# Transformer decoder block: causal attention, cross attention, quantized gated feed-forward

A Trainium2 kernel in Tile, and a series of changes to it. Each change is traced through the code, then its result is given.

Eight 128-row blocks of `xr` stay in SBUF while the loop over `steps` runs causal attention for eight groups of four heads, each product built on TensorE from high and low `F32R` parts made by `split`. Weights arrive by `nc.sync` DMA through the `raw` tag of `rawp`, and the 4-bit feed-forward weights are unpacked into `n8` between attention steps. In the last group `rawp`, `wvp` and `wkp` give way to `xa`, and `x0`, `xA`, `xB`, `xC` and `h3_load` run cross attention and the next layernorm beside the remaining self attention. A sorted list of `events` then interleaves the gate, up and down `Chain` objects over rotating PSUM banks. Tile orders the engines from the tracked reads and writes, and slot and bank counts decide what may be live together.

## The inputs

The reference program's inputs, by name, type and shape:

~~~text
x: float32 [8, 128, 512]
ctx_4096: float32 [8, 128, 512]
L0_attn_w_q: float32 [512, 4096]
L0_attn_w_k: float32 [512, 1024]
L0_attn_w_v: float32 [512, 1024]
L0_attn_w_o: float32 [4096, 512]
L0_ffn_gate_qweight: int32 [64, 1376]
L0_ffn_gate_scales: float16 [4, 1376]
L0_ffn_gate_zeros: int32 [4, 172]
L0_ffn_up_qweight: int32 [64, 1376]
L0_ffn_up_scales: float16 [4, 1376]
L0_ffn_up_zeros: int32 [4, 172]
L0_ffn_down_qweight: int32 [172, 512]
L0_ffn_down_scales: float16 [11, 512]
L0_ffn_down_zeros: int32 [11, 64]
~~~

## The kernel

This version passes the check below.

~~~python
from contextlib import ExitStack
import concourse.bass as bass
import concourse.tile as tile
from concourse import mybir
from concourse.masks import make_identity
from concourse._compat import with_exitstack
F32 = mybir.dt.float32
F32R = mybir.dt.float32r
F16 = mybir.dt.float16
BF16 = mybir.dt.bfloat16
I32 = mybir.dt.int32
I8 = mybir.dt.int8
AF = mybir.ActivationFunctionType
ALU = mybir.AluOpType
PSUM = bass.MemoryType.PSUM
P = 128
B = 8
H = 512
KT = 4
NG = 8
GH = 4
NH = 32
HB = 4
TH = 512
INTER = 1376
NFT = 11
EPS = 1e-5
SCALE = 128 ** -0.5
BIG = 3.0e38
NEG = -1.0e37
TINY = 1.0e-20
WARM = 14
@with_exitstack
def tile_decoder(
    ctx: ExitStack,
    tc: tile.TileContext,
    x: bass.AP,
    cx: bass.AP,
    wq: bass.AP,
    wk: bass.AP,
    wv: bass.AP,
    wo: bass.AP,
    gq: bass.AP,
    gs: bass.AP,
    gz: bass.AP,
    uq: bass.AP,
    us: bass.AP,
    uz: bass.AP,
    dq: bass.AP,
    dsc: bass.AP,
    dz: bass.AP,
    out: bass.AP,
):
    nc = tc.nc
    def pool(name, bufs=1, **kw):
        return tc.alloc_tile_pool(name=name, bufs=bufs, **kw)
    const = pool("const")
    xres = pool("xres")
    small = pool("small", 4)
    nqp = pool("nq")
    ident = const.tile([P, P], F32, name="ident")
    make_identity(nc, ident)
    mask = const.tile([P, P], F32, name="mask")
    nc.gpsimd.memset(mask, 0.0)
    nc.gpsimd.affine_select(
        mask, mask, [[-1, P]], ALU.is_ge, NEG, base=0, channel_multiplier=1
    )
    mhalf = const.tile([P, 1], F32, name="mhalf")
    nc.vector.memset(mhalf, -0.5)
    sh = const.tile([P, 1], I32, name="sh")
    nc.gpsimd.iota(sh, [[0, 1]], base=0, channel_multiplier=1)
    nc.vector.tensor_scalar(sh, sh, 7, 2, ALU.bitwise_and, ALU.logical_shift_left)
    xr = [xres.tile([P, H], F32, name=f"xr{b}", tag=f"xr{b}") for b in range(B)]
    def split(hi, lo, src, lo_eng=None):
        nc.scalar.copy(hi, src)
        (lo_eng or nc.vector).tensor_tensor(lo, src, hi.bitcast(F32), ALU.subtract)
    def mm3(ps, parts, start=True, stop=True):
        n = len(parts)
        for i, (lh, ll, rh, rl) in enumerate(parts):
            nc.tensor.matmul(ps, lh, rh, start=start and i == 0, stop=False)
            nc.tensor.matmul(ps, lh, rl, start=False, stop=False)
            nc.tensor.matmul(ps, ll, rh, start=False, stop=stop and i == n - 1)
    def layernorm(dst, src, by_act=False):
        st = small.tile([P, 6], F32, name="st", tag="st")
        mv = small.tile([P, 2], F32, name="mv", tag="mv")
        nc.vector.bn_stats(st, src)
        nc.vector.bn_aggr(mv, st)
        rs = small.tile([P, 1], F32, name="rs", tag="rs")
        nc.vector.tensor_scalar(rs, mv[:, 1:2], EPS, None, ALU.add)
        rstd = small.tile([P, 1], F32, name="rstd", tag="rstd")
        nc.gpsimd.tensor_tensor(rstd, rs, mhalf, ALU.pow)
        if by_act:
            nmr = small.tile([P, 1], F32, name="nmr", tag="nmr")
            nc.vector.tensor_scalar(nmr, mv[:, 0:1], rstd, -1.0, ALU.mult, ALU.mult)
            nc.scalar.activation(dst, src, AF.Identity, bias=nmr, scale=rstd)
        else:
            nc.vector.tensor_scalar(dst, src, mv[:, 0:1], rstd, ALU.subtract, ALU.mult)
    psum = pool("psum", space=PSUM)
    BANKS = {"j": 2, "s": 2, "t": 1, "a": 1, "o": 2}
    def bank(tag, shape, name):
        return psum.tile(shape, F32, name=name, tag=tag, bufs=BANKS[tag])
    work = pool("work", 2)
    vp = pool("v", 8)
    kp = pool("k", 2)
    wop = pool("wo", 5)
    qp = pool("q", 6)
    hp = pool("hT", side="right")
    wqp = pool("wq", 5, side="right")
    wkp = pool("wk", 1, side="right")
    wvp = pool("wv", 1, side="right")
    rawp = pool("raw", 4, side="right")
    hT = [
        [hp.tile([P, KT, TH], F32R, name=f"hT{p}{h}", tag=f"hT{p}{h}") for h in range(2)]
        for p in "hl"
    ]
    def prep(wpool, shape, src, name, lo_eng=None):
        raw = rawp.tile(shape, F32, name="raw", tag="raw")
        nc.sync.dma_start(raw, src)
        hi = wpool.tile(shape, F32R, name=name + "h", tag=name + "h")
        lo = wpool.tile(shape, F32R, name=name + "l", tag=name + "l")
        split(hi, lo, raw, lo_eng or nc.gpsimd)
        return hi, lo
    wq_t, wk_t, wv_t, wo_t = {}, {}, {}, {}
    q_t, k_t, v_t = {}, {}, {}
    def prep_wq(h, lo_eng=None):
        wq_t[h] = prep(
            wqp,
            [P, KT, P],
            wq[:, h * P : (h + 1) * P].rearrange("(kt p) d -> p kt d", p=P),
            "wq",
            lo_eng,
        )
    def prep_wk(g):
        wk_t[g] = prep(
            wkp,
            [P, KT, P],
            wk[:, g * P : (g + 1) * P].rearrange("(kt p) d -> p kt d", p=P),
            "wk",
        )
    def prep_wv(pr, i):
        wv_t[pr, i] = prep(
            wvp,
            [P, 2, 2 * P],
            wv[i * 2 * P : (i + 1) * 2 * P, pr * 2 * P : (pr + 1) * 2 * P].rearrange(
                "(kt p) d -> p kt d", p=P
            ),
            f"wv{i}",
        )
    def prep_wo(h):
        wo_t[h] = prep(wop, [P, H], wo[h * P : (h + 1) * P, :], "wo")
    def transpose4(src, tag):
        ps = bank(tag, [P, KT, P], "ps_x")
        for k in range(KT):
            nc.tensor.transpose(ps[:, k, :], src[:, k * P : (k + 1) * P], ident)
        return ps
    def load_h(b, tag="s", by_act=False):
        half, bb = divmod(b, HB)
        h1 = work.tile([P, H], F32, name="h1", tag=tag)
        layernorm(h1, xr[b], by_act)
        ps = transpose4(h1, "o")
        cs = slice(bb * P, (bb + 1) * P)
        split(hT[0][half][:, :, cs], hT[1][half][:, :, cs], ps)
    def proj(ps, w, half, cs):
        wh, wl = w
        mm3(
            ps,
            [
                (wh[:, k, :], wl[:, k, :], hT[0][half][:, k, cs], hT[1][half][:, k, cs])
                for k in range(KT)
            ],
        )
    def proj_q(g, half, j, pieces=(slice(0, TH),)):
        ps = bank("j", [P, TH], "ps_q")
        qh = qp.tile([P, TH], F32R, name="qh", tag="qh")
        ql = qp.tile([P, TH], F32R, name="ql", tag="ql")
        q_t[half, j] = qh, ql
        for cs in pieces:
            proj(ps[:, cs], wq_t[g * GH + j], half, cs)
            split(qh[:, cs], ql[:, cs], ps[:, cs])
            yield
    def proj_k(g, half, pieces=((0, HB),)):
        ps = bank("j", [P, HB, P], "ps_k")
        k2 = kp.tile([P, HB, 2, P], F32R, name="k2", tag="k2")
        k_t[half] = k2
        for b0, b1 in pieces:
            cs = slice(b0 * P, b1 * P)
            proj(ps[:, b0:b1, :].rearrange("p b t -> p (b t)"), wk_t[g], half, cs)
            split(k2[:, b0:b1, 0, :], k2[:, b0:b1, 1, :], ps[:, b0:b1, :])
            yield
    def proj_v(pr, b):
        half, bb = divmod(b, HB)
        cs = slice(bb * P, (bb + 1) * P)
        ps = bank("j", [P, 2 * P], "ps_v")
        parts = []
        for k in range(KT):
            wh, wl = wv_t[pr, k // 2]
            parts.append(
                (
                    hT[0][half][:, k, cs],
                    hT[1][half][:, k, cs],
                    wh[:, k % 2, :],
                    wl[:, k % 2, :],
                )
            )
        mm3(ps, parts)
        vh = vp.tile([P, 2 * P], F32R, name="vh", tag="vh")
        vl = vp.tile([P, 2 * P], F32R, name="vl", tag="vl")
        split(vh, vl, ps)
        v_t[pr, b] = vh, vl
    def softmax_rows(s, psums, nheads, masked):
        negm = small.tile([P, nheads], F32, name="negm", tag="negm")
        sums = small.tile([P, nheads], F32, name="sums", tag="sums")
        rec = small.tile([P, nheads], F32, name="rec", tag="rec")
        j = 0
        for ps in psums:
            n = ps.shape[1]
            if masked:
                nc.vector.tensor_tensor(
                    s[:, j : j + n, :],
                    ps[:, :, P : 2 * P],
                    mask.unsqueeze(1).to_broadcast([P, n, P]),
                    ALU.add,
                )
            else:
                nc.scalar.copy(s[:, j : j + n, :], ps[:, :, P : 2 * P])
            for i in range(n):
                nc.vector.tensor_tensor_reduce(
                    s[:, j + i, :],
                    ps[:, i, 0:P],
                    s[:, j + i, :],
                    -SCALE,
                    BIG,
                    ALU.add,
                    ALU.min,
                    negm[:, j + i : j + i + 1],
                )
            j += n
        for i in range(nheads):
            nc.scalar.activation(
                s[:, i, :],
                s[:, i, :],
                AF.Exp,
                bias=negm[:, i : i + 1],
                scale=-1.0,
                accum_out=sums[:, i : i + 1],
            )
        nc.vector.reciprocal(rec, sums)
        nc.vector.tensor_tensor(
            s, s, rec.unsqueeze(2).to_broadcast([P, nheads, P]), ALU.mult
        )
    def run(gen):
        for _ in gen:
            pass
    st_p = {}
    st_t = {}
    st_a = {}
    def att_s(g, b):
        half, bb = divmod(b, HB)
        k2 = k_t[half]
        cs = slice(bb * P, (bb + 1) * P)
        pss = []
        for jp in range(2):
            ps = bank("s", [P, 2, 2 * P], "ps_sc")
            for i in range(2):
                qh, ql = q_t[half, 2 * jp + i]
                rhs = k2[:, bb, :, :].rearrange("p a t -> p (a t)")
                nc.tensor.matmul(ps[:, i, :], qh[:, cs], rhs, start=True, stop=False)
                nc.tensor.matmul(ps[:, i, :], ql[:, cs], rhs, start=False, stop=True)
            pss.append(ps)
        s = work.tile([P, GH, P], F32, name="s", tag="s")
        softmax_rows(s, pss, GH, True)
        st_p[g, b] = s
    def att_t(g, b):
        pr = st_p.pop((g, b))
        ps = bank("t", [P, GH, P], "ps_pt")
        for j in range(GH):
            nc.tensor.transpose(ps[:, j, :], pr[:, j, :], ident)
        th = work.tile([P, GH * P], F32R, name="th", tag="th")
        tl = work.tile([P, GH * P], F32R, name="tl", tag="tl")
        split(th, tl, ps.rearrange("p a t -> p (a t)"))
        st_t[g, b] = th, tl
    def att_v(g, b):
        th, tl = st_t.pop((g, b))
        vh, vl = v_t[g // 2, b]
        cs = slice((g % 2) * P, (g % 2 + 1) * P)
        ps = bank("a", [P, GH * P], "ps_at")
        mm3(ps, [(vh[:, cs], vl[:, cs], th, tl)])
        ah = work.tile([P, GH * P], F32R, name="ah", tag="ah")
        al = work.tile([P, GH * P], F32R, name="al", tag="al")
        split(ah, al, ps)
        st_a[g, b] = ah, al
    def att_o(g, b):
        ah, al = st_a.pop((g, b))
        ps = bank("o", [P, H], "ps_o")
        parts = []
        for j in range(GH):
            wh, wl = wo_t[g * GH + j]
            js = slice(j * P, (j + 1) * P)
            parts.append((ah[:, js], al[:, js], wh, wl))
        mm3(ps, parts)
        nc.vector.tensor_tensor(xr[b], ps, xr[b], ALU.add)
    n8 = {
        "g": nqp.tile([P, KT, INTER], I8, name="n8g"),
        "u": nqp.tile([P, KT, INTER], I8, name="n8u"),
        "d": nqp.tile([P, NFT, H], I8, name="n8d"),
    }
    quant = {
        "g": (gq, gz, gs, KT, INTER),
        "u": (uq, uz, us, KT, INTER),
        "d": (dq, dz, dsc, NFT, H),
    }
    sT = {}
    rT = {}
    def col_scales(m):
        _, _, src, ngr, n = quant[m]
        nt = (n + P - 1) // P
        sT[m] = nqp.tile([P, nt, ngr], F32, name="sT" + m)
        nc.gpsimd.memset(sT[m], 1.0)
        for c0 in range(0, n, H):
            cw = min(n - c0, H)
            s16 = rawp.tile([P, 2 * H], F16, name="s16", tag="raw")
            nc.sync.dma_start(s16[:ngr, :cw], src[:, c0 : c0 + cw])
            s32 = rawp.tile([P, H], F32, name="s32", tag="raw")
            nc.vector.tensor_copy(s32[:ngr, :cw], s16[:ngr, :cw])
            for k in range(0, cw, P):
                w = min(P, cw - k)
                ps = bank("j", [P, 16], "ps_st")
                nc.tensor.transpose(ps[:w, :ngr], s32[:ngr, k : k + w], ident[:ngr, :ngr])
                nc.scalar.copy(sT[m][:w, (c0 + k) // P, :], ps[:w, :ngr])
        rT[m] = nqp.tile([P, nt, ngr], F32, name="rT" + m)
        nc.vector.tensor_scalar(rT[m], sT[m], 0.0, TINY, ALU.is_equal, ALU.mult)
        nc.vector.tensor_tensor(sT[m], sT[m], rT[m], ALU.add)
        nc.vector.reciprocal(rT[m], sT[m])
        nc.vector.tensor_tensor(
            rT[m][:, :, : ngr - 1], sT[m][:, :, : ngr - 1], rT[m][:, :, 1:], ALU.mult
        )
    def dequant(m, g, c0, c1):
        qsrc, zsrc, _, _, _ = quant[m]
        n = c1 - c0
        rows = min(16, qsrc.shape[0] - g * 16)
        p = rows * 8
        qr = rawp.tile([P, H], I32, name="qr", tag="raw")
        nc.sync.dma_start(
            qr[:p, :n],
            qsrc[g * 16 : g * 16 + rows, c0:c1]
            .rearrange("r n -> r () n")
            .to_broadcast([rows, 8, n]),
        )
        zw = rawp.tile([P, H // 8], I32, name="zw", tag="zw", bufs=2)
        nc.sync.dma_start(zw[:p, : n // 8], zsrc[g : g + 1, c0 // 8 : c1 // 8].to_broadcast([p, n // 8]))
        zi = rawp.tile([P, H // 8, 8], I32, name="zi", tag="zi", bufs=1)
        for e in range(8):
            nc.vector.tensor_scalar(
                zi[:p, : n // 8, e],
                zw[:p, : n // 8],
                4 * e,
                15,
                ALU.logical_shift_right,
                ALU.bitwise_and,
            )
        qi = rawp.tile([P, H], I32, name="qi", tag="qi", bufs=1)
        nc.vector.tensor_scalar(
            qi[:p, :n], qr[:p, :n], sh[:p], 15, ALU.logical_shift_right, ALU.bitwise_and
        )
        nc.vector.scalar_tensor_tensor(
            n8[m][:p, g, c0:c1],
            qi[:p, :n],
            -1.0,
            zi[:p, : n // 8, :].rearrange("p a e -> p (a e)"),
            ALU.add,
            ALU.subtract,
        )
    chunks = []
    for m in "gud":
        _, _, _, ngr, n = quant[m]
        for g in range(ngr):
            for c0 in range(0, n, H):
                chunks.append((m, g, c0, min(n, c0 + H)))
    warm = const.tile([P, TH], BF16, name="warm")
    nc.vector.memset(warm, 0.0)
    ps = bank("a", [P, TH], "ps_w")
    for _ in range(WARM):
        nc.tensor.matmul(ps, warm[:, :P], warm, start=True, stop=True)
    def load_x(b):
        nc.sync.dma_start(xr[b], x[b])
    load_x(0)
    load_x(1)
    prep_wk(0)
    load_x(2)
    load_x(3)
    prep_wq(0)
    kgen = proj_k(0, 0, ((0, 2), (2, 4)))
    qgen = proj_q(0, 0, 0, (slice(0, 2 * P), slice(2 * P, 4 * P)))
    load_h(0, "s", True)
    load_h(1, "th", True)
    next(kgen)
    next(qgen)
    prep_wq(1, nc.vector)
    load_h(2, "ah", True)
    load_h(3, "tl", True)
    next(kgen)
    next(qgen)
    prep_wq(2)
    prep_wq(3, nc.vector)
    prep_wv(0, 0)
    prep_wv(0, 1)
    for j in range(1, GH):
        run(proj_q(0, 0, j))
    for b in range(HB, B):
        load_x(b)
    for b in range(HB):
        proj_v(0, b)
    for b in range(HB, B):
        load_h(b)
    for j in range(GH):
        prep_wo(j)
    fl = {}
    xt = {"x": "j", "s": "j", "o": "j"}
    def x0(b):
        c = xa.tile([P, H], F32, name="c", tag="c")
        nc.sync.dma_start(c, cx[b])
        ch = xa.tile([P, H], F32R, name="ch", tag="ch")
        cl = xa.tile([P, H], F32R, name="cl", tag="cl")
        split(ch, cl, c, nc.gpsimd)
        psc = transpose4(c, xt["x"])
        c2 = xa.tile([P, KT, 2, P], F32R, name="c2", tag="c2")
        split(c2[:, :, 0, :], c2[:, :, 1, :], psc)
        fl["c", b] = ch, cl, c2
    def xA(b):
        h2 = xa.tile([P, H], F32, name="h2", tag="c")
        layernorm(h2, xr[b])
        psq = transpose4(h2, xt["x"])
        qh = xa.tile([P, KT, P], F32R, name="xqh", tag="xqh")
        ql = xa.tile([P, KT, P], F32R, name="xql", tag="xql", bufs=1)
        split(qh, ql, psq)
        fl["q", b] = qh, ql
    def xB(b):
        ch, cl, c2 = fl["c", b]
        qh, ql = fl.pop(("q", b))
        pss = bank(xt["s"], [P, 1, 2 * P], "ps_xs")
        for k in range(KT):
            rhs = c2[:, k, :, :].rearrange("p a t -> p (a t)")
            nc.tensor.matmul(pss[:, 0, :], qh[:, k, :], rhs, start=k == 0, stop=False)
            nc.tensor.matmul(pss[:, 0, :], ql[:, k, :], rhs, start=False, stop=k == KT - 1)
        s = xa.tile([P, 1, P], F32, name="xs", tag="xs")
        softmax_rows(s, [pss], 1, False)
        ph = xa.tile([P, P], F32R, name="xph", tag="xph")
        pl_ = xa.tile([P, P], F32R, name="xpl", tag="xpl")
        split(ph, pl_, s[:, 0, :])
        fl["p", b] = ph, pl_
    def xC(b):
        ch, cl, c2 = fl.pop(("c", b))
        ph, pl_ = fl.pop(("p", b))
        pso = bank(xt["o"], [P, H], "ps_xo")
        mm3(pso, [(ph, pl_, ch, cl)])
        nc.vector.tensor_tensor(xr[b], pso, xr[b], ALU.add)
    free = [
        i
        for i in range(8, 62)
        if not ((i // 4) % 4 in (0, 3) and i % 4 in (1, 2))
    ]
    chunk_steps = free[: len(chunks)]
    nf = {}
    def nf_load(m, t):
        w = min(P, INTER - t * P)
        if t < 5:
            nf[m, t] = wqp.tile(
                [P, KT, P], F32R, name="nf", tag={"g": "wqh", "u": "wql"}[m]
            )
        else:
            nf[m, t] = fw.tile([P, KT, P], F32R, name="nf", tag="nf", bufs=12)
        eng = nc.gpsimd.tensor_copy if t < 5 or m == "g" else nc.scalar.copy
        eng(nf[m, t][:, :, :w], n8[m][:, :, t * P : t * P + w])
    h3 = {}
    def h3_load(b, tag="j"):
        half, bb = divmod(b, HB)
        if bb == 0:
            h3[half] = [
                hp.tile([P, KT, TH], F32R, name=f"h3{p}", tag=f"hT{p}{half}") for p in "hl"
            ]
        t = xa.tile([P, H], F32, name="h3", tag="c") if half == 0 else fp.tile([P, H], F32, name="h3", tag="h3", bufs=1)
        layernorm(t, xr[b])
        ps = transpose4(t, tag)
        cs = slice(bb * P, (bb + 1) * P)
        split(h3[half][0][:, :, cs], h3[half][1][:, :, cs], ps)
    steps = [(g, b) for g in range(NG) for b in range(B)]
    att_s(0, 0)
    prev = None
    for i, (g, b) in enumerate(steps):
        half, bb = divmod(b, HB)
        if (g, b) == (NG - 1, 1):
            for pl in (rawp, wvp, wkp):
                pl.release()
            xa = pool("xa", 2, side="right", reuse_waits="tile")
        att_t(g, b)
        ng, nhalf = (g, 1) if half == 0 else (g + 1, 0)
        def proj_piece():
            if ng >= NG:
                return
            if bb == 0:
                run(proj_k(ng, nhalf))
            run(proj_q(ng, nhalf, bb))
            if ng % 2 == 0 and bb in (1, 2):
                for q in range(2):
                    proj_v(ng // 2, nhalf * HB + (bb - 1) * 2 + q)
        last = bb == HB - 1
        if i + 1 < len(steps) and not last:
            att_s(*steps[i + 1])
        if prev is not None:
            att_o(*prev)
        att_v(g, b)
        proj_piece()
        if i + 1 < len(steps) and last:
            att_s(*steps[i + 1])
        if half == 0 and g + 1 < NG:
            prep_wq((g + 1) * GH + bb)
            if bb == 1:
                prep_wk(g + 1)
        if half == 1 and g + 1 < NG:
            prep_wo((g + 1) * GH + bb)
        if g % 2 == 0 and half == 1 and bb >= 2 and g + 2 < NG:
            prep_wv(g // 2 + 1, bb - 2)
        if 3 <= i < 6:
            col_scales("gud"[i - 3])
        if i in chunk_steps:
            dequant(*chunks[chunk_steps.index(i)])
        if g == NG - 1:
            if 3 <= b:
                xC(b - 3)
            if 2 <= b:
                xB(b - 2)
            if 1 <= b:
                x0(b - 1)
                xA(b - 1)
            if 4 <= b:
                h3_load(b - 4)
            if b < 5:
                for m in "gu":
                    nf_load(m, b)
        prev = (g, b)
    att_o(*prev)
    for pl in (qp, wop, kp, vp, work):
        pl.release()
    fw = pool("fw", reuse_waits="tile")
    fp = pool("fp", 2, reuse_waits="tile")
    ring = ["j", "s", "o"]
    count = [0, 0]
    class Chain:
        def __init__(self, rounds, w, ratios, parts, finish):
            self.rounds, self.w, self.ratios = rounds, w, ratios
            self.parts, self.finish = parts, finish
        def emit(self, r):
            if r == 0:
                count[0] += 1
                self.ps = bank(ring[count[0] % 3], [P, TH], "ps_c")
            ps = self.ps[: self.w]
            lh, rh, rl = self.parts(r)
            nc.tensor.matmul(ps, lh, rh, start=r == 0, stop=False, skip_group_check=r > 0)
            nc.tensor.matmul(ps, lh, rl, start=False, stop=True, skip_group_check=r > 0)
            if r == self.rounds - 1:
                self.finish(ps)
                return
            sc = self.ratios[: self.w, r : r + 1]
            count[1] += 1
            if count[1] % 2:
                nc.scalar.activation(ps, ps, AF.Copy, scale=sc)
            else:
                nc.vector.tensor_scalar(ps, ps, sc, None, ALU.mult)
    sg_t = {}
    it_t = {}
    def gate_up(half, t, m):
        w = min(P, INTER - t * P)
        def parts(g):
            hh, hl = h3[half]
            return nf[m, t][:, g, :w], hh[:, g, :], hl[:, g, :]
        def finish(ps):
            sc = sT[m][:w, t, KT - 1 : KT]
            if m == "g":
                sg = fp.tile([P, TH], F32, name="sg", tag="sg")
                nc.scalar.activation(sg[:w], ps, AF.Silu, scale=sc)
                sg_t[half, t] = sg
                return
            sg = sg_t.pop((half, t))
            pr = fp.tile([P, TH], F32, name="pr", tag="pr")
            nc.vector.scalar_tensor_tensor(pr[:w], ps, sc, sg[:w], ALU.mult, ALU.mult)
            ih = fw.tile([P, TH], F32R, name="ih", tag="ih", bufs=NFT)
            il = fw.tile([P, TH], F32R, name="il", tag="il", bufs=NFT)
            split(ih[:w], il[:w], pr[:w], nc.gpsimd if t % 2 else nc.vector)
            it_t[half, t] = ih, il
        return Chain(KT, w, rT[m][:, t, :], parts, finish)
    nd_t = {}
    def down_w(half, g):
        w = min(P, INTER - g * P)
        t = late[0].tile([P, H], F32R, name="nfd", tag="nfd", bufs=6)
        nc.gpsimd.tensor_copy(t[:w], n8["d"][:w, g, :])
        nd_t[half, g] = t
    def down(half, ct):
        cs = slice(ct * P, (ct + 1) * P)
        def parts(g):
            if (half, g) not in nd_t:
                down_w(half, g)
            w = min(P, INTER - g * P)
            ih, il = it_t[half, g]
            return nd_t[half, g][:w, cs], ih[:w], il[:w]
        def finish(ps):
            o = late[0].tile([P, TH], F32, name="oT", tag="oT", bufs=4)
            sc = sT["d"][:, ct, NFT - 1 : NFT]
            if ct % 2:
                nc.scalar.activation(o, ps, AF.Copy, scale=sc)
            else:
                nc.vector.tensor_scalar(o, ps, sc, None, ALU.mult)
            pt = bank("t", [P, HB, P], "ps_f")
            for bb in range(HB):
                nc.tensor.transpose(pt[:, bb, :], o[:, bb * P : (bb + 1) * P], ident)
            o16 = late[0].tile([P, HB, P], F16, name="o16", tag="o16", bufs=2)
            nc.scalar.copy(o16, pt)
            for bb in range(HB):
                b = half * HB + bb
                nc.vector.tensor_tensor(xr[b][:, cs], xr[b][:, cs], o16[:, bb, :], ALU.add)
                nc.sync.dma_start(out[b][:, cs], xr[b][:, cs])
        return Chain(NFT, P, rT["d"][:, ct, :], parts, finish)
    xt.update(x="t", s="a", o="a")
    late = []
    def free_xa():
        xa.release()
        late.append(pool("late", side="right", reuse_waits="tile"))
    NC = 2 * NFT
    events = []
    D0, G1 = NC, NC + NFT
    D1 = G1 + NC
    for half, (gs_, ds_) in enumerate([(0, D0), (G1, D1)]):
        for c in range(NC):
            ch = gate_up(half, c // 2, "gu"[c % 2])
            for r in range(KT):
                events.append((gs_ + c + r, 1, c, lambda ch=ch, r=r: ch.emit(r)))
        for ct in range(KT):
            ch = down(half, ct)
            for r in range(NFT):
                events.append((ds_ + ct + r, 1, NC + ct, lambda ch=ch, r=r: ch.emit(r)))
        for g in range(4):
            events.append((ds_ - 6 + g, 2, 0, lambda half=half, g=g: down_w(half, g)))
    xs = [
        lambda: (xC(5), xB(6), x0(7), xA(7)),
        lambda: (xC(6), xB(7)),
        lambda: xC(7),
        free_xa,
    ]
    for k, f in enumerate(xs):
        events.append((k, 0, 1, f))
    for bb in range(HB):
        events.append((D0 - 8 + 2 * bb, 2, 1, lambda bb=bb: h3_load(HB + bb, "t")))
    for t in range(5, NFT):
        for k, m in enumerate("gu"):
            events.append((2 * (t - 5) + k, 2, 0, lambda m=m, t=t: nf_load(m, t)))
    for e in sorted(events, key=lambda e: e[:3]):
        e[3]()
    for pl in (late[0], wqp, hp, fp, fw, psum, nqp, small, xres, const):
        pl.release()
_INS = [
    "x",
    "ctx_4096",
    "L0_attn_w_q",
    "L0_attn_w_k",
    "L0_attn_w_v",
    "L0_attn_w_o",
    "L0_ffn_gate_qweight",
    "L0_ffn_gate_scales",
    "L0_ffn_gate_zeros",
    "L0_ffn_up_qweight",
    "L0_ffn_up_scales",
    "L0_ffn_up_zeros",
    "L0_ffn_down_qweight",
    "L0_ffn_down_scales",
    "L0_ffn_down_zeros",
]
_OUTS = [((8, 128, 512), "float32")]
def kernel(**inputs):
    import numpy as _np
    import concourse.bacc as _bacc
    import concourse.tile as _tile
    from concourse import mybir as _mybir
    from concourse.bass_utils import run_bass_kernel_spmd as _run
    nc = _bacc.Bacc("TRN2", target_bir_lowering=False, num_devices=1)
    arrays, args = {}, []
    for name in _INS:
        a = _np.ascontiguousarray(inputs[name])
        arrays[f"in_{name}_dram"] = a
        args.append(
            nc.dram_tensor(
                f"in_{name}_dram", a.shape, _mybir.dt.from_np(a.dtype), kind="ExternalInput"
            ).ap()
        )
    for i, (shape, dtype) in enumerate(_OUTS):
        dt = _mybir.dt.from_np(_np.dtype(dtype))
        args.append(nc.dram_tensor(f"out_{i}_dram", shape, dt, kind="ExternalOutput").ap())
    with _tile.TileContext(nc, schedule_with_timeline_sim=True) as tc:
        tile_decoder(tc, *args)
    r = _run(nc, [arrays], core_ids=[0])
    got = tuple(r.results[0][f"out_{i}_dram"] for i in range(len(_OUTS)))
    return got[0]
~~~

## The check

Each version is built for the chip and then run in the instruction-level simulator with its race detector on. The run must end, and the outputs must be finite and agree with the reference within bounds. A version can fail by a data race (a PSUM bank conflict among them), a semaphore race, a deadlock, NaN or inf, wrong values, a read of memory that it has not written, or a refusal by the build. The simulator fills memory that was never written with NaN and refuses most reads of bytes that still belong to an earlier tile. Tile gives a tile its slot at its first write; tiles of one tag take their slots in the order in which the code first writes them, while other ready work may be reordered; a deadlock over slots is found when the kernel is built.

## Change 1, to the kernel above

~~~diff
--- before.py
+++ after.py
@@ -30,6 +30,8 @@
 NEG = -1.0e37
 TINY = 1.0e-20
 WARM = 14
+XS, XO, XH = "j", "j", "j"
+PM, LA = 2, True
 @with_exitstack
 def tile_decoder(
     ctx: ExitStack,
@@ -207,7 +209,7 @@
         vl = vp.tile([P, 2 * P], F32R, name="vl", tag="vl")
         split(vh, vl, ps)
         v_t[pr, b] = vh, vl
-    def softmax_rows(s, psums, nheads, masked):
+    def softmax_rows(s, psums, nheads, masked, mul_eng):
         negm = small.tile([P, nheads], F32, name="negm", tag="negm")
         sums = small.tile([P, nheads], F32, name="sums", tag="sums")
         rec = small.tile([P, nheads], F32, name="rec", tag="rec")
@@ -245,7 +247,7 @@
                 accum_out=sums[:, i : i + 1],
             )
         nc.vector.reciprocal(rec, sums)
-        nc.vector.tensor_tensor(
+        mul_eng.tensor_tensor(
             s, s, rec.unsqueeze(2).to_broadcast([P, nheads, P]), ALU.mult
         )
     def run(gen):
@@ -254,6 +256,8 @@
     st_p = {}
     st_t = {}
     st_a = {}
+    def pool_mul(g, b):
+        return g == NG - 1 and b >= PM
     def att_s(g, b):
         half, bb = divmod(b, HB)
         k2 = k_t[half]
@@ -268,7 +272,7 @@
                 nc.tensor.matmul(ps[:, i, :], ql[:, cs], rhs, start=False, stop=True)
             pss.append(ps)
         s = work.tile([P, GH, P], F32, name="s", tag="s")
-        softmax_rows(s, pss, GH, True)
+        softmax_rows(s, pss, GH, True, nc.gpsimd if pool_mul(g, b) else nc.vector)
         st_p[g, b] = s
     def att_t(g, b):
         pr = st_p.pop((g, b))
@@ -339,7 +343,7 @@
         n = c1 - c0
         rows = min(16, qsrc.shape[0] - g * 16)
         p = rows * 8
-        qr = rawp.tile([P, H], I32, name="qr", tag="raw")
+        qr = rawp.tile([P, H], I32, name="qr", tag="qr", bufs=2)
         nc.sync.dma_start(
             qr[:p, :n],
             qsrc[g * 16 : g * 16 + rows, c0:c1]
@@ -415,7 +419,7 @@
     for j in range(GH):
         prep_wo(j)
     fl = {}
-    xt = {"x": "j", "s": "j", "o": "j"}
+    xt = {"x": "j", "s": XS, "o": XO}
     def x0(b):
         c = xa.tile([P, H], F32, name="c", tag="c")
         nc.sync.dma_start(c, cx[b])
@@ -428,7 +432,7 @@
         fl["c", b] = ch, cl, c2
     def xA(b):
         h2 = xa.tile([P, H], F32, name="h2", tag="c")
-        layernorm(h2, xr[b])
+        layernorm(h2, xr[b], LA)
         psq = transpose4(h2, xt["x"])
         qh = xa.tile([P, KT, P], F32R, name="xqh", tag="xqh")
         ql = xa.tile([P, KT, P], F32R, name="xql", tag="xql", bufs=1)
@@ -443,7 +447,7 @@
             nc.tensor.matmul(pss[:, 0, :], qh[:, k, :], rhs, start=k == 0, stop=False)
             nc.tensor.matmul(pss[:, 0, :], ql[:, k, :], rhs, start=False, stop=k == KT - 1)
         s = xa.tile([P, 1, P], F32, name="xs", tag="xs")
-        softmax_rows(s, [pss], 1, False)
+        softmax_rows(s, [pss], 1, False, nc.vector)
         ph = xa.tile([P, P], F32R, name="xph", tag="xph")
         pl_ = xa.tile([P, P], F32R, name="xpl", tag="xpl")
         split(ph, pl_, s[:, 0, :])
@@ -472,14 +476,14 @@
         eng = nc.gpsimd.tensor_copy if t < 5 or m == "g" else nc.scalar.copy
         eng(nf[m, t][:, :, :w], n8[m][:, :, t * P : t * P + w])
     h3 = {}
-    def h3_load(b, tag="j"):
+    def h3_load(b, tag=XH):
         half, bb = divmod(b, HB)
         if bb == 0:
             h3[half] = [
                 hp.tile([P, KT, TH], F32R, name=f"h3{p}", tag=f"hT{p}{half}") for p in "hl"
             ]
         t = xa.tile([P, H], F32, name="h3", tag="c") if half == 0 else fp.tile([P, H], F32, name="h3", tag="h3", bufs=1)
-        layernorm(t, xr[b])
+        layernorm(t, xr[b], LA)
         ps = transpose4(t, tag)
         cs = slice(bb * P, (bb + 1) * P)
         split(h3[half][0][:, :, cs], h3[half][1][:, :, cs], ps)
@@ -680,7 +684,7 @@
     import concourse.tile as _tile
     from concourse import mybir as _mybir
     from concourse.bass_utils import run_bass_kernel_spmd as _run
-    nc = _bacc.Bacc("TRN2", target_bir_lowering=False, num_devices=1)
+    nc = _bacc.Bacc("TRN2", target_bir_lowering=False, num_devices=1, dynamic_dma_scratch_size=1024)
     arrays, args = {}, []
     for name in _INS:
         a = _np.ascontiguousarray(inputs[name])
~~~

The change moves the late `att_s` normalizing multiply to GpSimd, makes the `xA` and `h3_load` layernorms finish on ScalarE, gives `qr` its own two-slot tag, and shrinks the DMA scratch. Two things are to be checked: whether all pools still fit in SBUF with the added `qr` slots, and whether the GpSimd multiply touches only SBUF operands and is ordered before `att_t` reads `s`.

`rawp` now holds four `raw` and two `qr` slots of 2 KiB, two `zw` slots of 256 bytes, and one `zi` and one `qi` of 2 KiB, which is 16.5 KiB per partition. The other pools live then sum to about 188.4 KiB, among them `hT` 32 and `q` 24. The total is about 204.9 KiB. The Trainium skill's SBUF page leaves 208 of 224 KiB beside a 16 KiB scratch, so the pools fit even before the smaller scratch returns space. Every `dma_start` is on `nc.sync`, so no software descriptors need the larger scratch. Later `xa` needs 29 KiB and replaces 28.5 KiB of `rawp`, `wvp` and `wkp`; the spare 3.1 KiB covers the rest.

The multiply's operands are `s` from `work` and `rec` from `small`, both SBUF. The PSUM tiles in `psums` are read only by VectorE and ScalarE lines above it, which respects the PSUM page of the Trainium skill. The multiply reads `s` after the `AF.Exp` and `rec` after `nc.vector.reciprocal`, and `att_t` reads the `s` it writes. Tile turns these tracked dependencies into waits.

With `LA` true, `layernorm` computes `rstd` times `src` plus `nmr`, the same value.

Verdict: it passes the check.

Result: the version passed the check.

## Change 2, on top of change 1

~~~diff
--- before.py
+++ after.py
@@ -104,13 +104,13 @@
     work = pool("work", 2)
     vp = pool("v", 8)
     kp = pool("k", 2)
-    wop = pool("wo", 5)
+    wop = pool("wo", 8)
     qp = pool("q", 6)
     hp = pool("hT", side="right")
     wqp = pool("wq", 5, side="right")
     wkp = pool("wk", 1, side="right")
     wvp = pool("wv", 1, side="right")
-    rawp = pool("raw", 4, side="right")
+    rawp = pool("raw", 3, side="right")
     hT = [
         [hp.tile([P, KT, TH], F32R, name=f"hT{p}{h}", tag=f"hT{p}{h}") for h in range(2)]
         for p in "hl"
@@ -343,7 +343,7 @@
         n = c1 - c0
         rows = min(16, qsrc.shape[0] - g * 16)
         p = rows * 8
-        qr = rawp.tile([P, H], I32, name="qr", tag="qr", bufs=2)
+        qr = rawp.tile([P, H], I32, name="qr", tag="raw")
         nc.sync.dma_start(
             qr[:p, :n],
             qsrc[g * 16 : g * 16 + rows, c0:c1]
@@ -419,7 +419,7 @@
     for j in range(GH):
         prep_wo(j)
     fl = {}
-    xt = {"x": "j", "s": XS, "o": XO}
+    xt = {"x": "j", "s": "j", "o": "j"}
     def x0(b):
         c = xa.tile([P, H], F32, name="c", tag="c")
         nc.sync.dma_start(c, cx[b])
~~~

The change raises `wop` to eight buffers, lowers `rawp` to three, returns `qr` to the `raw` tag, and writes the `xt` tags as literals. Two things are to be checked: whether every `raw` tile can be split and freed without waiting on work that needs a later `raw` tile, and whether the larger `wop` fits in SBUF beside the other pools, `xa` included.

Each `prep` writes one `raw` tile, and `split` reads it into `hi` and `lo`. `wq` has five slots, so head n reuses head n − 5, whose last `proj_q` belongs to an earlier step. `prep_wk(g + 1)` at `bb == 1` follows `proj_k(g, 1)` at `bb` 0. `prep_wv` in the second half follows the last `proj_v` of the old pair. With eight `wo` slots, head n reuses head n − 8, whose last reader `att_o(g - 1, 7)` is written in step (g, 0). `s16` frees on its copy to `s32`, `s32` on its transposes, `qr` on the write of `qi`. The `s16` copy alone writes a later `raw` tile, the `s32` that follows it, so it needs one more slot beside its own, and the tiles before it free without it. Every other freeing reader needs only tiles loaded earlier, so three slots drain in order.

`wop` is now 8 × 2 × 2 KiB = 32 KiB and `rawp` 10.5 KiB, for about 210.9 KiB in all. The version it starts from passes `dynamic_dma_scratch_size=1024`, which, counted in bytes per partition like the 16 KiB scratch, leaves 223 of 224 KiB, and every `dma_start` is on `nc.sync`, whose hardware descriptors use no SBUF ring by the Trainium skill's DMA page. `xa` needs 29 KiB; 22.5 released plus 12 spare hold it.

Verdict: it passes the check.

Result: the version passed the check.

## Change 3, on top of change 2

~~~diff
--- before.py
+++ after.py
@@ -343,7 +343,7 @@
         n = c1 - c0
         rows = min(16, qsrc.shape[0] - g * 16)
         p = rows * 8
-        qr = rawp.tile([P, H], I32, name="qr", tag="raw")
+        qr = rawp.tile([P, H], I32, name="qr", tag="qr", bufs=2)
         nc.sync.dma_start(
             qr[:p, :n],
             qsrc[g * 16 : g * 16 + rows, c0:c1]
@@ -419,7 +419,7 @@
     for j in range(GH):
         prep_wo(j)
     fl = {}
-    xt = {"x": "j", "s": "j", "o": "j"}
+    xt = {"x": "j", "s": XS, "o": XO}
     def x0(b):
         c = xa.tile([P, H], F32, name="c", tag="c")
         nc.sync.dma_start(c, cx[b])
~~~

The change gives `qr` its own two-slot tag in `rawp` and takes the `xt` score and output tags from `XS` and `XO`. Two things are to be checked: whether the extra `qr` slots fit in SBUF beside the eight-buffer `wop`, and whether the last `dequant` is issued before `rawp` is released and `xa` takes its bytes.

`rawp` holds three `raw` slots and two `qr` slots of 2 KiB, 512 bytes of `zw`, and 4 KiB for `zi` and `qi`, which is 14.5 KiB. The remaining pools, with `wop` at 32 KiB, sum to about 200.4 KiB. The total of 214.9 KiB lies under the 223 KiB that `dynamic_dma_scratch_size=1024` leaves of 224. When `rawp`, `wvp` and `wkp` go, 26.5 KiB returns beside 8 KiB spare, and `xa` needs 29 KiB.

`chunks` has 12 entries for `g`, 12 for `u` and 11 for `d`, 35 in all. `free` skips two of four indices in some rows, and its 35th entry is i = 54, step (6, 6). The release stands at `(NG - 1, 1)`, i = 57, and the last `prep`, `prep_wo(31)`, is at i = 55. Each `qr` frees when `qi` is written, and `qi` when `scalar_tensor_tensor` writes `n8`, so two slots suffice without any later tile.

`XS` and `XO` are both "j", so the score and output tiles keep the two `j` banks.

Verdict: it passes the check.

Result: the version passed the check.

## Change 4, to the kernel above

~~~diff
--- before.py
+++ after.py
@@ -646,7 +646,7 @@
         free_xa,
     ]
     for k, f in enumerate(xs):
-        events.append((k, 0, 1, f))
+        events.append((2 * k, 0, 1, f))
     for bb in range(HB):
         events.append((D0 - 8 + 2 * bb, 2, 1, lambda bb=bb: h3_load(HB + bb, "t")))
     for t in range(5, NFT):
@@ -654,7 +654,7 @@
             events.append((2 * (t - 5) + k, 2, 0, lambda m=m, t=t: nf_load(m, t)))
     for e in sorted(events, key=lambda e: e[:3]):
         e[3]()
-    for pl in (late[0], wqp, hp, fp, fw, psum, nqp, small, xres, const):
+    for pl in (late[0], rawp, wqp, hp, fp, fw, psum, nqp, small, xres, const):
         pl.release()
 _INS = [
     "x",
@@ -680,7 +680,7 @@
     import concourse.tile as _tile
     from concourse import mybir as _mybir
     from concourse.bass_utils import run_bass_kernel_spmd as _run
-    nc = _bacc.Bacc("TRN2", target_bir_lowering=False, num_devices=1)
+    nc = _bacc.Bacc("TRN2", target_bir_lowering=False, num_devices=1, dynamic_dma_scratch_size=1024)
     arrays, args = {}, []
     for name in _INS:
         a = _np.ascontiguousarray(inputs[name])
~~~

The change spaces the closing `xs` events two ticks apart, adds `rawp` to the final release tuple, and shrinks the DMA scratch. Two things are to be checked: whether every pool in the final tuple is still allocated when its `release()` runs there, and whether `xC(7)` and `free_xa` still precede the first `h3_load` of the second half and the first use of `late[0]`.

`rawp` is bound by `rawp = pool("raw", 4, side="right")`. Inside the step loop, at `(g, b) == (NG - 1, 1)`, which is step 57 of 64, the line `for pl in (rawp, wvp, wkp):` calls `pl.release()` on it, and `xa` is then allocated on the same side. The name `rawp` stays bound to that released pool. The final tuple begins `(late[0], rawp, wqp, ...`. Its first iteration releases `late[0]`, which `free_xa` allocated and which is still live. Its second iteration calls `release()` on `rawp` a second time, on a pool whose allocation ended in the step loop. The loop stops there, with `wqp` and the rest not reached.

The event order itself holds. The `xs` keys are now 0, 2, 4 and 6, so `xC(7)` runs at 4 and `free_xa` at 6. `D0` is 22, so `h3_load(4)` comes at 14 and the first `down_w`, which uses `late[0]`, at 16.

The second release is met while the kernel is being traced, so the build ends before any instruction is simulated.

Verdict: the build refuses it.

Result: the version was refused by the build.

~~~text
AssertionError: Pool already released
  line 697, in kernel: tile_decoder(tc, *args)
  line 658, in tile_decoder: pl.release()
~~~

## Change 5, to the kernel above

~~~diff
--- before.py
+++ after.py
@@ -525,13 +525,13 @@
         if i in chunk_steps:
             dequant(*chunks[chunk_steps.index(i)])
         if g == NG - 1:
-            if 3 <= b:
-                xC(b - 3)
-            if 2 <= b:
-                xB(b - 2)
             if 1 <= b:
                 x0(b - 1)
                 xA(b - 1)
+            if 2 <= b:
+                xB(b - 2)
+            if 3 <= b:
+                xC(b - 3)
             if 4 <= b:
                 h3_load(b - 4)
             if b < 5:
@@ -640,8 +640,9 @@
         for g in range(4):
             events.append((ds_ - 6 + g, 2, 0, lambda half=half, g=g: down_w(half, g)))
     xs = [
-        lambda: (xC(5), xB(6), x0(7), xA(7)),
-        lambda: (xC(6), xB(7)),
+        lambda: (x0(7), xA(7), xB(6)),
+        lambda: (xC(5), xB(7)),
+        lambda: xC(6),
         lambda: xC(7),
         free_xa,
     ]
~~~

The change issues `x0` and `xA` before `xB` and `xC` in each last-group step and spreads the closing `xs` calls over one more event. Two things are to be checked: whether the two-slot `ch` and `cl` tags can free for `x0(b - 1)` through the later-written `xC(b - 3)`, and whether single-slot `xql` can free through `xB(b - 2)` with two `j` banks.

At step b, `x0(b - 1)` loads `c`, splits it into `ch` and `cl`, and separately transposes it into a `j` bank drained to `c2`. The `ch` and `cl` slots hold blocks b − 2 and b − 3, and b − 3 frees after the matmuls of `xC(b - 3)`. Those read `ph` and `pl_` from the previous step and nothing of block b − 1, so they may be scheduled ahead of the waiting split. Meanwhile `c` keeps one `c` slot and `h2` takes the other. The `c2` slot was freed by `xB(b - 3)` one step earlier.

In these calls the `j` banks are first written as `psc`, `psq`, `pss`, `pso`, and from b = 4 then by `h3_load`. `psc` drains into `c2`. `psq` keeps one bank while its `ql` waits for the single `xql` slot, held by block b − 2. `pss` takes the bank that `psc` left, its matmuls read that `ql` and free it, and `psq` drains. Softmax drains `pss`, and `pso` gets a bank.

In the closing events `psq` waits on `t` while `xB(6)` uses `a`, so the chain again ends. `free_xa` has key 4, ahead of `down_w` at 16.

Verdict: it passes the check.

Result: the version passed the check.

## Change 6, on top of change 2

~~~diff
--- before.py
+++ after.py
@@ -343,7 +343,7 @@
         n = c1 - c0
         rows = min(16, qsrc.shape[0] - g * 16)
         p = rows * 8
-        qr = rawp.tile([P, H], I32, name="qr", tag="raw")
+        qr = rawp.tile([P, H], I32, name="qr", tag="qr", bufs=2)
         nc.sync.dma_start(
             qr[:p, :n],
             qsrc[g * 16 : g * 16 + rows, c0:c1]
@@ -419,7 +419,7 @@
     for j in range(GH):
         prep_wo(j)
     fl = {}
-    xt = {"x": "j", "s": "j", "o": "j"}
+    xt = {"x": "j", "s": XS, "o": XO}
     def x0(b):
         c = xa.tile([P, H], F32, name="c", tag="c")
         nc.sync.dma_start(c, cx[b])
@@ -432,7 +432,7 @@
         fl["c", b] = ch, cl, c2
     def xA(b):
         h2 = xa.tile([P, H], F32, name="h2", tag="c")
-        layernorm(h2, xr[b], LA)
+        layernorm(h2, xr[b])
         psq = transpose4(h2, xt["x"])
         qh = xa.tile([P, KT, P], F32R, name="xqh", tag="xqh")
         ql = xa.tile([P, KT, P], F32R, name="xql", tag="xql", bufs=1)
~~~

The change gives `qr` its own two-slot tag, takes two `xt` tags from `XS` and `XO`, and returns the `xA` layernorm's last step to VectorE. Two things are to be checked: whether `rawp` with the added `qr` slots fits in SBUF beside the larger `wop`, and whether `h2` is still written in turn within the two-slot `c` tag that `x0` and `h3_load` share.

`rawp` holds three `raw` and two `qr` slots of 2 KiB, two `zw` slots of 256 bytes, and one `zi` and one `qi` of 2 KiB, which is 14.5 KiB. With `wop` at 32 KiB the other pools sum to about 200.4 KiB. The total of 214.9 KiB lies below the 223 KiB left by the 1024-byte scratch of the version it starts from. `xa`, 29 KiB, fits in the 26.5 KiB released plus 8 KiB spare.

At step b the `c` tag is written as `c` of block b − 1 by DMA, `h2` of b − 1, then `h3` of b − 4. `c` frees after its transposes and the split into `ch` and `cl`, whose slot `xC(b - 3)`, written above, gives up. `h2` frees after four transposes. The first write of `h2` moves from ScalarE to `nc.vector.tensor_scalar(dst, src, mv[:, 0:1], rstd, ALU.subtract, ALU.mult)`, at the same place in the code, so the order within the tag is unchanged.

That line yields (`xr` − mean) × `rstd`, the same normalization, and Tile makes it wait for the GpSimd `rstd`.

Verdict: it passes the check.

Result: the version passed the check.

## Change 7, to the kernel above

~~~diff
--- before.py
+++ after.py
@@ -157,7 +157,7 @@
         half, bb = divmod(b, HB)
         h1 = work.tile([P, H], F32, name="h1", tag=tag)
         layernorm(h1, xr[b], by_act)
-        ps = transpose4(h1, "o")
+        ps = transpose4(h1, "j")
         cs = slice(bb * P, (bb + 1) * P)
         split(hT[0][half][:, :, cs], hT[1][half][:, :, cs], ps)
     def proj(ps, w, half, cs):
@@ -525,13 +525,13 @@
         if i in chunk_steps:
             dequant(*chunks[chunk_steps.index(i)])
         if g == NG - 1:
-            if 3 <= b:
-                xC(b - 3)
-            if 2 <= b:
-                xB(b - 2)
             if 1 <= b:
                 x0(b - 1)
                 xA(b - 1)
+            if 2 <= b:
+                xB(b - 2)
+            if 3 <= b:
+                xC(b - 3)
             if 4 <= b:
                 h3_load(b - 4)
             if b < 5:
~~~

The change moves the `load_h` transposes from PSUM tag `o` to `j` and issues `x0` and `xA` before `xB` and `xC` in the last group. Two things are to be checked: whether `load_h(2)` and `load_h(3)` can get a `j` bank while `kgen` and `qgen` are between pieces, and whether `ch`, `cl` and `xql` slots free in the new order.

`BANKS` gives `j` two banks. `kgen` has pieces `((0, 2), (2, 4))` and `qgen` two slices of 256 columns; each takes one bank at its first piece and keeps it until the second piece is split. `load_h(0)` and `load_h(1)` pass their `ps_x` through `j` and free it into `hT`. Then the first `next(kgen)` writes `ps_k` and the first `next(qgen)` writes `ps_q`, so both banks are held.

`load_h(2)` now needs a `j` bank for `transpose4(h1, "j")`. A bank returns only after a second piece, whose matmuls read `hT` columns 256 to 511. Those columns are written by the splits of `load_h(2)` and `load_h(3)`. The transpose waits for a bank, the bank for the second piece, and the second piece for the transpose. Each link is a slot or data dependency, so reordering cannot open the circle.

The last-group order is sound by itself: `xC(b - 3)` frees `ch` and `cl` without needing block b − 1, and `xB(b - 2)` frees `xql` using the bank `psc` left. The build stalls in the prologue first.

Verdict: it deadlocks.

Result: the version deadlocked.

~~~text
DeadlockException: Deadlock detected!
Tile zi_1644 (needed by I-1645, InstTensorScalarPtr from kernel.py::353) is waiting for a slot of tag 'zi' (without tag= or offset=, a tile's tag is its name) of pool 'raw' (bufs=1); all of that tag's slots are held by zi_1542.
Tile zw_1834 (needed by I-1835, InstDMACopy from kernel.py::350) is waiting for a slot of tag 'zw' (without tag= or offset=, a tile's tag is its name) of pool 'raw' (bufs=2); all of that tag's slots are held by zw_1642, zw_1738.
Tile ps_x_252 (needed by I-253, InstMatmult from kernel.py::154) is waiting for a slot of tag 'j' of pool 'psum' (bufs=2); all of that tag's slots are held by ps_k_201, ps_q_217.
Tile h1_487 (needed by I-496, InstTensorScalarPtr from kernel.py::97) is waiting for a slot of tag 's' of pool 'work' (bufs=2); all of that tag's slots are held by h1_453, h1_470.
[cut]
~~~
